# A change to a kernel

A Trainium2 kernel in raw Bass. Each change is traced through the code before it is run; then its result is given, and at the end why.

## The kernel

This version passes the check below. Parts that the changes do not touch are left out, as marked.

~~~python
from contextlib import ExitStack
import concourse.bass as bass
from concourse import mybir
ALU = mybir.AluOpType
ACT = mybir.ActivationFunctionType
F32 = mybir.dt.float32
F32R = mybir.dt.float32r
U16 = mybir.dt.uint16
P = 128
HEADS, D = 16, 64
PAIRS = HEADS // 2
TOK = 512
CH = TOK // P
CHUNKS = TOK // D
AUG = D + 1
HALF = PAIRS // 2
EPS_ATTN = 1e-6
EPS_NORM = 1e-5
W0, W1, S0, S1, O0, O1 = range(6)
def by_dma(n):
    return n % PAIRS < PAIRS - 1 and n >= 3
def units_by_dma(n):
    return sum(by_dma(m) for m in range(n + 1))
def unit_fills(g, p, blocks):
    n = g * PAIRS + p
    keys = divmod(n + 3, PAIRS) if n + 3 < blocks * PAIRS else None
    queries = divmod(n + 2, PAIRS) if n + 2 < blocks * PAIRS else None
    more = g + 1 < blocks
    head, tail = [], []
    if p == 0:
        head, tail = [("V1", 0, g)], [("V1", 1, g)]
    if p in (1, 2):
        head = [("V1", p + 1, g)]
        if more:
            tail = [("xT", p - 1, g + 1)]
    if 3 <= p < PAIRS - 1 and more:
        head = [("V0", p - 3, g + 1)]
    if p in (3, 4):
        tail = [("leaf", p - 3, g)]
    if p in (5, 6) and more:
        tail = [("gate", p - 5, g + 1)]
    fills = [(("K", keys[1], keys[0]), W0)] if keys else []
    fills += [(name, S1) for name in head]
    if queries:
        fills.append((("Q", queries[1], queries[0]), S0))
    fills += [(name, W1) for name in tail]
    if p == PAIRS - 1:
        fills += [(("oT", p, g), W1), (("y", 0, g), O1), (("y", 1, g), S1)]
    elif not by_dma(n):
        fills.append((("oT", p, g), S1))
    return fills
FIRST = [(("xT", 0, 0), W0), (("xT", 1, 0), W1), (("V0", 0, 0), O1), (("V0", 1, 0), W0), (("tree", 0, 0), W1),
         (("V0", 2, 0), O1), (("K", 0, 0), W0), (("V0", 3, 0), O1), (("Q", 0, 0), W1), (("tree", 1, 0), O0),
         (("gate", 0, 0), S0), (("gate", 1, 0), S1), (("kT", 0, 0), W0), (("K", 1, 0), W0), (("Q", 1, 0), W1),
         (("kT", 1, 0), W0), (("K", 2, 0), W0)]
def attention_and_tree_layer(nc, x, Wq, bq, Wk, bk, Wv, bv, Wo, bo,
                             tree_Wq, routers, leaf_keys, leaf_values, Wout_w, Wout_b, out):
    batches, seq, hid = x.shape
    KT_ = hid // P
    PER_BATCH = seq // TOK
    BLOCKS = batches * PER_BATCH
    UNITS = BLOCKS * PAIRS
# ... lines 63 to 66 left out
    LT = leaves // P
    LEVEL_STEPS = 2 * depth + 1
    assert KT_ == 2 and LT == 2 and nodes == leaves - 1 and Wq.shape[1] == inner
    x_rows = x.rearrange("b (t c p) d -> (b t) p c d", c=CH, p=P)
    out_rows = out.rearrange("b (t c p) d -> (b t) p c d", c=CH, p=P)
    bank_of, count_of, uses = {}, {}, [0] * 6
    uses_before = {}
    def enter(fills):
        for name, bank in fills:
            uses[bank] += 1
            bank_of[name], count_of[name] = bank, uses[bank]
    enter(FIRST)
    for n in range(UNITS):
        uses_before[n] = list(uses)
        enter(unit_fills(n // PAIRS, n % PAIRS, BLOCKS))
    def is_first(n):
        return (n // PAIRS) % PER_BATCH == 0
    def is_last(n):
        return (n // PAIRS) % PER_BATCH == PER_BATCH - 1
    sums_after, total = {}, 0
    for n in range(UNITS):
        total += CHUNKS - (1 if is_last(n) else 0)
        sums_after[n] = total
    sums_after[-1] = 0
    with ExitStack() as ctx:
        def sb(name, shape, dt=F32):
            return ctx.enter_context(nc.sbuf_tensor(name, shape, dt))
        def sem(name):
            return ctx.enter_context(nc.semaphore(name))
        wq = sb("wq", [P, 2, KT_, inner], F32R)
        wk = sb("wk", [P, 2, KT_, inner], F32R)
        wv = sb("wv", [P, 2, KT_, inner], F32R)
        wo = sb("wo", [P, 2, PAIRS, hid], F32R)
        route = sb("route", [P, 2, KT_, leaves], F32R)
        tree_w = sb("tree_w", [P, 2, LT, hid], F32R)
        ident = sb("ident", [P, P])
# ... lines 103 to 109 left out
        y_buf = sb("y_buf", [P, CH, hid])
        xn = sb("xn", [P, CH, hid])
        stats = sb("stats", [P, CH, 6])
        mean_var = sb("mean_var", [P, CH, 2])
        rstd = sb("rstd", [P, CH])
        xnT = sb("xnT", [P, 2, 2, KT_, TOK], F32R)
        v_aug = sb("v_aug", [P, 2, CH, 2 * HALF * AUG])
        ffn_tok = sb("ffn_tok", [P, CH * leaves * 2 + CH * leaves // 2])
        gate = ffn_tok[:, 0:CH * leaves].rearrange("p (c n) -> p c n", c=CH)
        leaf_even = ffn_tok[:, CH * leaves:2 * CH * leaves].rearrange("p (c n) -> p c n", c=CH)
        leaf_odd = ffn_tok[:, 2 * CH * leaves:].rearrange("p (c n) -> p c n", c=CH)
        leafT = sb("leafT", [P, 2, LT, TOK], F32R)
        kT = sb("kT", [P, 2, TOK])
        qT = sb("qT", [P, 2, TOK])
        ex = sb("ex", [P, 2, TOK])
        k_tok = sb("k_tok", [P, CH, P])
        k_planes = sb("k_planes", [P, 2, TOK], U16)
        k_turned = sb("k_turned", [P, 2 * CH, P], U16)
        o_planes = leaf_odd.rearrange("p c n -> p (c n)").bitcast(U16).rearrange("p (s n) -> p s n", s=2)
        def o_turned(p):
            place = gate if p < HALF else xn
            return place[:, 2 * (p % 2):2 * (p % 2) + 2].rearrange("p c n -> p (c n)").bitcast(U16)\
                .rearrange("p (k f) -> p k f", f=P)
        aT = sb("aT", [P, 2, 2, CH, D])
        snaps = sb("snaps", [P, CHUNKS - 1, AUG])
        state = sb("state", [P, 2, PAIRS, AUG])
        o_tok = sb("o_tok", [P, 2, CH // 2, P])
        den = sb("den", [P, 2, CH])
        rden = sb("rden", [P, 2, CH])
        with nc.sbuf_tensor("stage", [P, 4, KT_ * inner], F32) as stage:
            pass
        with nc.sbuf_tensor("o_full", [P, 2, PAIRS, TOK], F32) as o_full:
            pass
        oT = sb("oT", [P, 2, PAIRS, TOK], F32R)
        def weight_halves(weights, staged, tiles, source):
            staged = staged.rearrange("p (t n) -> p t n", t=tiles)
            source = source.rearrange("(t p) n -> p t n", p=P)
            if tiles == KT_:
                at = [(slice(None), slice(None), slice(i * inner // 2, (i + 1) * inner // 2)) for i in range(2)]
            else:
                at = [(slice(None), slice(i * tiles // 2, (i + 1) * tiles // 2), slice(None)) for i in range(2)]
            return [(source[a], staged[a], weights[:, 0][a], weights[:, 1][a]) for a in at]
        halves = {}
        for j, (name, weights, tiles, source) in enumerate((("wv", wv, KT_, Wv), ("wk", wk, KT_, Wk),
                                                            ("wq", wq, KT_, Wq), ("wo", wo, PAIRS, Wo))):
            for i, parts in enumerate(weight_halves(weights, stage[:, j], tiles, source)):
                halves[f"{name}{i}"] = parts
        HI_ORDER = ["wv0", "wv1", "wk0", "wk1", "wq0", "wq1", "wo0", "wo1"]
        LO_VECTOR = ["wv0", "wk0", "wq0", "wo0", "wo1"]
        LO_POOL = ["wv1", "wk1", "wq1"]
        small = [ffn_tok[:, i * 2 * hid:(i + 1) * 2 * hid].rearrange("p (t n) -> p t n", t=2) for i in range(4)]
        routers_in, tree_wq_in, leaf_in, wout_in = small
        tree_cols = [xn[:, 0:2].rearrange("p c n -> p (c n)"), xn[:, 2:4].rearrange("p c n -> p (c n)"),
                     k_tok[:, :, :].rearrange("p c f -> p (c f)")]
        leafvT, woutT, routersT = [t.rearrange("p (t n) -> p t n", t=2) for t in tree_cols]
        def banks(name):
            return ctx.enter_context(nc.psum_tensor(name, [P, 2, 512], F32))
        w_pair, s_pair, o_pair, kv_pair = banks("w_pair"), banks("s_pair"), banks("o_pair"), banks("kv_pair")
        bank_at = [pair[:, i] for pair in (w_pair, s_pair, o_pair) for i in range(2)]
        def psum_of(name):
            return bank_at[bank_of[name]]
        LOADS, STORES = 3 * 16, 6 * 16
        loaded = {n: sem(f"{n}_loaded") for n in ("wv0", "wv1", "wk0", "wk1", "wq0", "wq1", "wo0", "wo1",
                                                  "small", "bias", "bv", "y_bias")}
        x_loaded = [sem("x0_loaded"), sem("x1_loaded")]
        x_consumed = sem("x_consumed")
        ident_ready = sem("ident_ready")
        consts_ready = sem("consts_ready")
# ... lines 178 to 192 left out
        xn_ready = sem("xn_ready")
# ... lines 194 to 211 left out
        o_turned_in = sem("o_turned_in")
        o_whole = sem("o_whole")
        o_low = sem("o_low")
        oT_hi = sem("oT_hi")
        leaf_step = sem("leaf_step")
        y_stored = sem("y_stored")
        def passes(lhs, rhs):
            return ((lhs(0), rhs(0)), (lhs(0), rhs(1)), (lhs(1), rhs(0)))
        def split_low(eng, name, done):
            _, staged, hi, lo = halves[name]
            eng.wait_ge(split_hi, HI_ORDER.index(name) + 1)
            eng.tensor_tensor(lo, staged, hi.bitcast(F32), ALU.subtract).then_inc(done, 1)
        hi_count, his = {}, 0
        for name in [("xT", 0, 0), ("xT", 1, 0), ("tree", 0, 0), ("tree", 1, 0)] + \
                [f for n in range(UNITS) for f, _ in unit_fills(n // PAIRS, n % PAIRS, BLOCKS) if f[0] in ("xT", "leaf")]:
            his += 1
            hi_count[name] = his
        exp_order = [f for f, _ in FIRST if f[0] in "KQ"] + \
            [f for n in range(UNITS) for f, _ in unit_fills(n // PAIRS, n % PAIRS, BLOCKS) if f[0] in "KQ"]
        exp_count = {f: i + 1 for i, f in enumerate(exp_order)}
        block = ctx.enter_context(nc.Block())
        @block.sync
        def _(sp):
            def load_block(g):
                dst, src, done = x_in[:, g % 2], x_rows[g], x_loaded[g % 2]
                sp.dma_start(dst[:, 0::2], src[:, 0::2]).then_inc(done, 16)
                sp.dma_start(dst[0:D, 1::2], src[D:P, 1::2]).then_inc(done, 16)
                sp.dma_start(dst[D:P, 1::2], src[0:D, 1::2]).then_inc(done, 16)
            load_block(0)
            for i, b in enumerate((bq, bk)):
                sp.dma_start(bias_rows[i * PAIRS:(i + 1) * PAIRS, :],
                             b.rearrange("(r n) -> r n", n=P)).then_inc(loaded["bias"], 16)
            sp.wait_ge(consts_ready, 1)
            sp.dma_start(routers_in[:, 0], routers[0:P, :]).then_inc(loaded["small"], 16)
            sp.dma_start(routers_in[0:nodes - P, 1], routers[P:nodes, :]).then_inc(loaded["small"], 16)
            for dst, src in ((tree_wq_in, tree_Wq), (leaf_in, leaf_values), (wout_in, Wout_w)):
                sp.dma_start(dst, src.rearrange("(t p) n -> p t n", p=P)).then_inc(loaded["small"], 16)
            def load(name):
                source, staged, _, _ = halves[name]
                sp.dma_start(staged, source).then_inc(loaded[name], 16)
            load("wv0")
            load("wv1")
            sp.dma_start(bv_all[:, :], bv.partition_broadcast(P)).then_inc(loaded["bv"], 16)
            for name in ("wk0", "wk1", "wq0", "wq1"):
                load(name)
            load_block(1)
            sp.dma_start(y_bias[:, 0], bo.partition_broadcast(P)).then_inc(loaded["y_bias"], 16)
            sp.dma_start(y_bias[:, 1], Wout_b.partition_broadcast(P)).then_inc(loaded["y_bias"], 16)
            load("wo0")
            load("wo1")
            def turn_keys(m):
                sp.wait_ge(k_apart, m - 1)
                if m > 2:
                    sp.wait_ge(k_whole, m - 2)
                sp.dma_start_transpose(k_turned[:, :, :], k_planes[:, :, :].rearrange("p s t -> p (s t)"))\
                  .then_inc(k_turned_in, 16)
            def turn_output(n):
                g, p = divmod(n, PAIRS)
                sp.wait_ge(o_apart, units_by_dma(n))
                if p == HALF and g + 1 < BLOCKS:
                    name = ("xT", 1, g + 1)
                    sp.wait_ge(drained[bank_of[name]], count_of[name])
                if n >= 5:
                    sp.wait_ge(o_whole, units_by_dma(n) - 2)
                sp.dma_start_transpose(o_turned(p), o_planes.rearrange("p s n -> p (s n)")).then_inc(o_turned_in, 16)
            def store(g):
                for i in range(2):
                    name = ("y", i, g)
                    sp.wait_ge(drained[bank_of[name]], count_of[name])
                    even, odd = 2 * i, 2 * i + 1
                    sp.dma_start(out_rows[g, :, even], y_buf[:, even]).then_inc(y_stored, 16)
                    sp.dma_start(out_rows[g, D:P, odd], y_buf[0:D, odd]).then_inc(y_stored, 16)
                    sp.dma_start(out_rows[g, 0:D, odd], y_buf[D:P, odd]).then_inc(y_stored, 16)
            turn_keys(2)
            for n in range(UNITS):
                g, p = divmod(n, PAIRS)
                if p == 0 and g:
                    store(g - 1)
                if by_dma(n):
                    turn_output(n)
                if n + 3 < UNITS:
                    turn_keys(n + 3)
                if p == 6 and g + 2 < BLOCKS:
                    sp.wait_ge(x_consumed, CH * (g + 1))
                    load_block(g + 2)
            store(BLOCKS - 1)
            sp.wait_ge(y_stored, STORES * BLOCKS)
        @block.gpsimd
        def _(pool):
            pool.memset(routers_in[:, 1], 0.0).then_inc(consts_ready, 1)
            pool.memset(ident[:, :], 0.0).then_inc(pool_step, 1)
            pool.wait_ge(pool_step, 1)
            pool.affine_select(out=ident[:, :], in_=ident[:, :], compare_op=ALU.not_equal, fill=1.0, base=0,
                               pattern=[[-1, P]], channel_multiplier=1).then_inc(ident_ready, 1)
            pool.memset(minus_half[:, :], -0.5).then_inc(pool_step, 1)
            def ones(half):
                heads = v_aug[:, half].rearrange("p c (h e) -> p c h e", e=AUG)
                pool.memset(heads[:, :, :, D:AUG].rearrange("p c h e -> p c (h e)"), 1.0)\
                    .then_inc(ones_ready, 1)
            def inverse_deviation(g):
                pool.wait_ge(moments_ready, g + 1)
                pool.tensor_scalar(rstd[:, :], mean_var[:, :, 1], EPS_NORM, None, ALU.add).then_inc(rstd_ready, 1)
                pool.wait_ge(rstd_ready, 2 * g + 1)
                pool.tensor_tensor(rstd[:, :], rstd[:, :], minus_half[:, :], ALU.pow).then_inc(rstd_ready, 1)
# ... lines 316 to 324 left out
            def mask(n):
                pool.wait_ge(s_copied, n + 1)
                for a in range(2):
                    part = aT[a * D:(a + 1) * D, n % 2].rearrange("p h c q -> p (h c) q")
                    pool.affine_select(out=part, in_=part, compare_op=ALU.is_ge, fill=0.0, base=0,
                                       pattern=[[0, 2 * CH], [1, D]], channel_multiplier=-1).then_inc(a_masked, 1)
                pool.wait_ge(a_masked, 2 * n + 2)
            def residual(g, c):
                if g:
                    pool.wait_ge(y_stored, STORES * g)
                pool.wait_ge(x_loaded[g % 2], LOADS * (g // 2 + 1))
                pool.tensor_tensor(y_buf[:, c], x_in[:, g % 2, c], y_bias[:, 0], ALU.add).then_inc(x_consumed, 1)
                pool.wait_ge(x_consumed, CH * g + c + 1)
            def gates(g):
                for i in range(2):
                    name = ("gate", i, g)
                    pool.wait_ge(drained[bank_of[name]], count_of[name])
                pool.tensor_scalar(gate, gate, 0.5, 0.5, ALU.mult, ALU.add).then_inc(leaf_step, 1)
            def level(l, g):
                n = 1 << l
                bufs = (leaf_even, leaf_odd)
                src, dst = bufs[l % 2], bufs[(l + 1) % 2]
                kids = dst[:, :, 0:2 * n].rearrange("p c (n k) -> p c n k", k=2)
                left, right = kids[:, :, :, 0], kids[:, :, :, 1]
                g_l = gate[:, :, n - 1:2 * n - 1]
                pool.wait_ge(leaf_step, g * LEVEL_STEPS + 2 * l + 1)
                if l == 0:
                    pool.tensor_copy(right, g_l).then_inc(leaf_step, 1)
                    pool.tensor_scalar(left, g_l, -1.0, 1.0, ALU.mult, ALU.add).then_inc(leaf_step, 1)
                    return
                pool.tensor_tensor(right, src[:, :, 0:n], g_l, ALU.mult).then_inc(leaf_step, 1)
                pool.wait_ge(leaf_step, g * LEVEL_STEPS + 2 * l + 2)
                pool.tensor_tensor(left, src[:, :, 0:n], right, ALU.subtract).then_inc(leaf_step, 1)
            RESIDUAL_AT = (1, 3, 4, 5)
            FIRST_LEVELS = {0: range(0, 5), 1: range(5, 7), 2: range(7, depth)}
            def take_apart(m):
                g, p = divmod(m, PAIRS)
                pool.wait_ge(drained[bank_of["K", p, g]], count_of["K", p, g])
                if m > 2:
                    pool.wait_ge(k_turned_in, 16 * (m - 2))
                pool.tensor_copy(k_planes[:, :, :], kT[:, m % 2].bitcast(U16).rearrange("p (t s) -> p s t", s=2))\
                    .then_inc(k_apart, 1)
                pool.wait_ge(k_apart, m - 1)
            def take_output_apart(n):
                k = units_by_dma(n)
                pool.wait_ge(o_normed, n + 1)
                if k > 1:
                    pool.wait_ge(o_turned_in, 16 * (k - 1))
                pool.tensor_copy(o_planes, o_tok[:, :, :, :].rearrange("p b t n -> p (b t n)").bitcast(U16)
                                 .rearrange("p (n s) -> p s n", s=2)).then_inc(o_apart, 1)
                pool.wait_ge(o_apart, k)
            def put_together(m):
                pool.wait_ge(k_turned_in, 16 * (m - 1))
                pool.wait_ge(kv_filled, m)
                pool.tensor_copy(k_tok[:, :, :].rearrange("p c f -> p (c f)").bitcast(U16)
                               .rearrange("p (n s) -> p s n", s=2),
                               k_turned[:, :, :].rearrange("p (s c) f -> p s (c f)", s=2)).then_inc(k_whole, 1)
                pool.wait_ge(k_whole, m - 1)
            mask(0)
            gates(0)
            pool.wait_ge(leaf_step, 1)
            take_apart(2)
            for n in range(UNITS):
                g, p = divmod(n, PAIRS)
                if n == 0:
                    inverse_deviation(1)
                    pool.wait_ge(rstd_ready, 4)
                if n + 1 < UNITS:
                    mask(n + 1)
                if n + 2 < UNITS:
                    put_together(n + 2)
                if by_dma(n):
                    take_output_apart(n)
                if n + 3 < UNITS:
                    take_apart(n + 3)
                if p in RESIDUAL_AT:
                    residual(g, RESIDUAL_AT.index(p))
                if n in FIRST_LEVELS:
                    for l in FIRST_LEVELS[n]:
                        level(l, 0)
                    pool.wait_ge(leaf_step, 2 * FIRST_LEVELS[n][-1] + 3)
                if p == PAIRS - 1 and g + 1 < BLOCKS:
                    gates(g + 1)
                    pool.wait_ge(o_turned_in, 16 * units_by_dma(n))
                    for l in range(depth):
                        if l == 4 and g + 2 < BLOCKS:
                            inverse_deviation(g + 2)
                            pool.wait_ge(rstd_ready, 2 * g + 6)
                        level(l, g + 1)
                    pool.wait_ge(leaf_step, (g + 2) * LEVEL_STEPS)
        @block.scalar
        def _(act):
            def split_high(name):
                _, staged, hi, _ = halves[name]
                act.wait_ge(loaded[name], 16)
                act.activation(hi, staged, ACT.Copy).then_inc(split_hi, 1)
            def high(name, dst, n_cols=TOK):
                act.wait_ge(filled[bank_of[name]], count_of[name])
                act.activation(dst, psum_of(name)[:, 0:n_cols], ACT.Copy).then_inc(hi_ready, 1)
            def exponential(name):
                kind, p, _ = name
                slot = 0 if kind == "K" else 1
                col = p + (PAIRS if kind == "K" else 0)
                act.wait_ge(filled[bank_of[name]], count_of[name])
                act.activation(ex[:, slot], psum_of(name), ACT.Relu, scale=-1.0, bias=neg_bias[:, col:col + 1])\
                   .then_inc(relu_ready, 1)
                act.wait_ge(relu_ready, exp_count[name])
                act.activation(ex[:, slot], ex[:, slot], ACT.Exp, scale=-1.0).then_inc(exp_ready, 1)
            def half_gates(name):
                i = name[1]
                act.wait_ge(filled[bank_of[name]], count_of[name])
                act.activation(gate[:, 2 * i:2 * i + 2, :].rearrange("p c n -> p (c n)"), psum_of(name),
                               ACT.Tanh, scale=0.5).then_inc(drained[bank_of[name]], 1)
            def copy_keys(name):
                act.wait_ge(filled[bank_of[name]], count_of[name])
                act.activation(k_tok[:, :, :].rearrange("p c f -> p (c f)"), psum_of(name), ACT.Copy)\
                   .then_inc(drained[bank_of[name]], 1)
            def high_of_output(name):
                _, p, g = name
                if g == 0 and p == 0:
                    act.wait_ge(split_lo, len(LO_VECTOR))
                    act.wait_ge(split_lo_pool, len(LO_POOL))
                act.wait_ge(filled[bank_of[name]], count_of[name])
                act.activation(oT[:, 0, p], psum_of(name), ACT.Copy).then_inc(oT_hi, 1)
            def put_output_together(n):
                g, p = divmod(n, PAIRS)
                k = units_by_dma(n)
                act.wait_ge(o_turned_in, 16 * k)
                act.activation(o_full[:, 1, p].bitcast(U16).rearrange("p (n s) -> p s n", s=2),
                               o_turned(p).rearrange("p (s k) q -> p s (k q)", s=2), ACT.Copy).then_inc(o_whole, 1)
            def high_of_turned(n):
                g, p = divmod(n, PAIRS)
                act.wait_ge(o_whole, units_by_dma(n))
                act.activation(oT[:, 0, p], o_full[:, 1, p], ACT.Copy).then_inc(oT_hi, 1)
            def copy_scores(n):
                act.wait_ge(s_filled, n + 1)
                act.activation(aT[:, n % 2].rearrange("p h c q -> p h (c q)"), s_pair[:, :, 0:CH * D],
                               ACT.Copy).then_inc(s_copied, 1)
            def copy_tree(i, src, dst):
                act.wait_ge(treeT_filled, i + 1)
                act.activation(dst, src, ACT.Copy).then_inc(treeT_ready, 1)
            copy_tree(0, bank_at[S0], tree_cols[2])
            split_high("wv0")
            for t in range(KT_):
                high(("xT", t, 0), xnT[:, 0, 0, t])
            split_high("wv1")
            act.wait_ge(route_filled, 1)
# ... lines 472 to 483 left out
            for i in range(2):
                half_gates(("gate", i, 0))
            copy_keys(("kT", 0, 0))
            split_high("wo0")
            exponential(("K", 1, 0))
            copy_scores(0)
            split_high("wo1")
            exponential(("Q", 1, 0))
            copy_keys(("kT", 1, 0))
            exponential(("K", 2, 0))
            for n in range(UNITS):
                if n + 1 < UNITS:
                    copy_scores(n + 1)
                turned = n and by_dma(n - 1)
                if turned:
                    put_output_together(n - 1)
                for name, _ in unit_fills(n // PAIRS, n % PAIRS, BLOCKS):
                    kind, i, g = name
                    if turned and kind != "K":
                        high_of_turned(n - 1)
                        turned = False
                    if kind in "KQ":
                        exponential(name)
                    elif kind == "oT":
                        high_of_output(name)
                    elif kind == "xT":
                        high(name, xnT[:, g % 2, 0, i])
                    elif kind == "leaf":
                        high(name, leafT[:, 0, i])
                    elif kind == "gate":
                        half_gates(name)
                if turned:
                    high_of_turned(n - 1)
        @block.vector
        def _(dve):
            def layer_norm(g):
                dve.wait_ge(x_loaded[g % 2], LOADS * (g // 2 + 1))
                for c in range(CH):
                    dve.bn_stats(stats[:, c], x_in[:, g % 2, c]).then_inc(stats_step, 1)
                for c in range(CH):
                    dve.wait_ge(stats_step, g * CH + c + 1)
                    last = dve.bn_aggr(mean_var[:, c], stats[:, c])
                last.then_inc(moments_ready, 1)
            def normalise(g):
                dve.wait_ge(moments_ready, g + 1)
                dve.wait_ge(rstd_ready, 2 * g + 2)
                if g == 1:
                    dve.wait_ge(filled[bank_of["tree", 1, 0]], count_of["tree", 1, 0])
                if g > 1:
                    dve.wait_ge(o_whole, units_by_dma((g - 1) * PAIRS - 2))
                for c in range(CH):
                    last = dve.tensor_scalar(xn[:, c], x_in[:, g % 2, c], mean_var[:, c, 0:1], rstd[:, c:c + 1],
                                             ALU.subtract, ALU.mult)
                last.then_inc(xn_ready, 1)
            def low(name, dst, hi, n_cols=TOK):
                dve.wait_ge(hi_ready, hi_count[name])
                dve.tensor_tensor(dst, psum_of(name)[:, 0:n_cols], hi.bitcast(F32), ALU.subtract)\
                   .then_inc(drained[bank_of[name]], 1)
            def phi(name):
                kind, p, b = name
                slot, dst = (0, kT[:, p % 2]) if kind == "K" else (1, qT[:, p % 2])
                col = p + (PAIRS if kind == "K" else 0)
                dve.wait_ge(exp_ready, exp_count[name])
                dve.scalar_tensor_tensor(out=dst, in0=psum_of(name), scalar=bias_one[:, col:col + 1],
                                         in1=ex[:, slot], op0=ALU.add, op1=ALU.max)\
                   .then_inc(drained[bank_of[name]], 1)
            def values(name):
                half, c, _ = int(name[0][1]), name[1], name[2]
                n = 2 * HALF * D
                dst = v_aug[:, half, c].rearrange("p (h e) -> p h e", e=AUG)[:, :, 0:D]
                dve.wait_ge(filled[bank_of[name]], count_of[name])
                dve.tensor_tensor(dst, psum_of(name).rearrange("p (h e) -> p h e", e=D),
                                  bv_all[:, half * n:(half + 1) * n].rearrange("p (h e) -> p h e", e=D), ALU.add)\
                   .then_inc(drained[bank_of[name]], 1)
            def low_of_output(name):
                _, p, g = name
                dve.wait_ge(oT_hi, g * PAIRS + p + 1)
                dve.tensor_tensor(oT[:, 1, p], psum_of(name), oT[:, 0, p].bitcast(F32), ALU.subtract)\
                   .then_inc(drained[bank_of[name]], 1)
            def output(name):
                i = name[1]
                dve.wait_ge(x_consumed, CH * (name[2] + 1))
                dve.wait_ge(filled[bank_of[name]], count_of[name])
                dve.tensor_tensor(y_buf[:, 2 * i:2 * i + 2], psum_of(name).rearrange("p (c d) -> p c d", d=hid),
                                  y_buf[:, 2 * i:2 * i + 2], ALU.add)\
                   .then_inc(drained[bank_of[name]], 1)
            def low_of_turned(n):
                g, p = divmod(n, PAIRS)
                dve.wait_ge(oT_hi, n + 1)
                dve.tensor_tensor(oT[:, 1, p], o_full[:, 1, p], oT[:, 0, p].bitcast(F32), ALU.subtract)\
                   .then_inc(o_low, 1)
            def norm(n):
                v = o_pair[:, :, 0:CH * AUG].rearrange("p b (t e) -> p b t e", e=AUG)
                dve.wait_ge(o_filled, n + 1)
                dve.tensor_scalar(den[:, :, :], v[:, :, :, D], EPS_ATTN, None, ALU.add).then_inc(den_step, 1)
                dve.wait_ge(den_step, 2 * n + 1)
                dve.reciprocal(rden[:, :, :], den[:, :, :]).then_inc(den_step, 1)
                dve.wait_ge(den_step, 2 * n + 2)
                if n and by_dma(n - 1):
                    dve.wait_ge(o_apart, units_by_dma(n - 1))
                dve.tensor_tensor(o_tok[:, :, :, :].rearrange("p b t (h e) -> p b (t h) e", e=D), v[:, :, :, 0:D],
                                  rden[:, :, :].unsqueeze(3).to_broadcast([P, 2, CH, D]), ALU.mult)\
                   .then_inc(o_normed, 1)
            def carry(n):
# ... lines 588 to 592 left out
                for c in range(CHUNKS):
                    added = kv_pair[:, c % 2, (c // 2) * AUG:(c // 2 + 1) * AUG]
                    if c == CHUNKS - 1 and is_last(n):
                        return
                    dst = state[:, g % 2, p] if c == CHUNKS - 1 else snaps[:, c]
                    if c == 0 and is_first(n):
                        dve.tensor_copy(dst, added).then_inc(sum_ready, 1)
                        continue
                    if c:
                        dve.wait_ge(sum_ready, done + c)
                    so_far = state[:, (g - 1) % 2, p] if c == 0 else snaps[:, c - 1]
                    dve.tensor_tensor(dst, added, so_far, ALU.add).then_inc(sum_ready, 1)
            layer_norm(0)
# ... lines 606 to 609 left out
            dve.tensor_scalar(bias_one[:, :], kv_pair[:, 1, 0:2 * PAIRS], 1.0, None, ALU.add).then_inc(bias_ready, 1)
            for t in range(KT_):
                low(("xT", t, 0), xnT[:, 0, 1, t], xnT[:, 0, 0, t])
            dve.wait_ge(route_hi, 1)
            dve.tensor_tensor(route[:, 1].rearrange("p t n -> p (t n)"), kv_pair[:, 0],
                              route[:, 0].bitcast(F32).rearrange("p t n -> p (t n)"), ALU.subtract)\
               .then_inc(route_ready, 1)
            dve.wait_ge(loaded["bv"], 16)
            values(("V0", 0, 0))
            values(("V0", 1, 0))
            split_low(dve, "wk0", split_lo)
            low(("tree", 0, 0), tree_w[:, 1, 0], tree_w[:, 0, 0], hid)
            values(("V0", 2, 0))
            split_low(dve, "wq0", split_lo)
            phi(("K", 0, 0))
            values(("V0", 3, 0))
            phi(("Q", 0, 0))
            low(("tree", 1, 0), tree_w[:, 1, 1], tree_w[:, 0, 1], hid)
            layer_norm(1)
            split_low(dve, "wo0", split_lo)
            phi(("K", 1, 0))
            split_low(dve, "wo1", split_lo)
            carry(0)
            phi(("Q", 1, 0))
            phi(("K", 2, 0))
            for n in range(UNITS):
                g, p = divmod(n, PAIRS)
                norm(n)
                if n + 1 < UNITS:
                    carry(n + 1)
                if n == 0:
                    normalise(1)
                turned = n and by_dma(n - 1)
                for name, _ in unit_fills(g, p, BLOCKS):
                    kind, i, b = name
                    if turned and kind not in ("K", "V0", "V1"):
                        low_of_turned(n - 1)
                        turned = False
                    if kind in "KQ":
                        phi(name)
                    elif kind == "oT":
                        low_of_output(name)
                        if p == PAIRS - 1 and g + 2 < BLOCKS:
                            layer_norm(g + 2)
                            normalise(g + 2)
                    elif kind in ("V0", "V1"):
                        values(name)
                    elif kind == "xT":
                        low(name, xnT[:, b % 2, 1, i], xnT[:, b % 2, 0, i])
                    elif kind == "leaf":
                        low(name, leafT[:, 1, i], leafT[:, 0, i])
                    elif kind == "y":
                        output(name)
                if turned:
                    low_of_turned(n - 1)
        @block.tensor
        def _(pe):
            waited = {}
            def until(signal, count):
                if waited.get(id(signal), 0) < count:
                    waited[id(signal)] = count
                    pe.wait_ge(signal, count)
            def split_product(dst, lhs, rhs, tiles, at_half=None, at_last=None):
                steps = [s for t in range(tiles) for s in passes(lambda a, t=t: lhs(a, t), lambda a, t=t: rhs(a, t))]
                for i, (l, r) in enumerate(steps):
                    if at_half and i == len(steps) // 2:
                        at_half()
                    if at_last and i == len(steps) - 1:
                        at_last()
                    last = pe.matmul(dst, l, r, start=i == 0, stop=i == len(steps) - 1)
                return last
            Y_TILES = list(range(PAIRS, PAIRS + LT)) + list(range(PAIRS))
            def output_rows(dst, i, g):
                for c in (2 * i, 2 * i + 1):
                    cols = slice(c * P, (c + 1) * P)
                    for t in Y_TILES:
                        if c == 0 and t in (0, PAIRS - 2):
                            until(o_low, units_by_dma(g * PAIRS + max(t, PAIRS - 3)))
                        if c == 0 and t == PAIRS - 1:
                            until(drained[bank_of["oT", t, g]], count_of["oT", t, g])
                        for j, (a, b) in enumerate(((0, 0), (0, 1), (1, 0))):
                            last = pe.matmul(dst[:, (c % 2) * hid:(c % 2 + 1) * hid],
                                             oT[:, a, t, tile_of_output(c)] if t < PAIRS else leafT[:, a, t - PAIRS, cols],
                                             wo[:, b, t] if t < PAIRS else tree_w[:, b, t - PAIRS],
                                             start=t == Y_TILES[0] and j == 0, stop=t == Y_TILES[-1] and j == 2)
                return last
            def tile_of_output(c):
                at = c % 2 * (CH // 2) + c // 2
                return slice(at * P, (at + 1) * P)
            def fill(name, at_half=None, at_last=None):
                kind, i, g = name
                bank, dst = bank_of[name], psum_of(name)
                if count_of[name] > 1:
                    until(drained[bank], count_of[name] - 1)
                if kind in "KQ":
                    wt = wk if kind == "K" else wq
                    last = split_product(dst, lambda a, t: wt[:, a, t, i * P:(i + 1) * P],
                                         lambda a, t: xnT[:, g % 2, a, t], KT_, at_half, at_last)
                elif kind in ("V0", "V1"):
                    half, n = int(kind[1]), 2 * HALF * D
                    last = split_product(dst, lambda a, t: xnT[:, g % 2, a, t, i * P:(i + 1) * P],
                                         lambda a, t: wv[:, a, t, half * n:(half + 1) * n], KT_, at_half, at_last)
                elif kind in ("xT", "leaf"):
                    src = xn if kind == "xT" else leaf_even
                    for c in range(CH):
                        to = dst[:, c * P:(c + 1) * P].rearrange("p (a q) -> p a q", a=2)
                        to = to[:, ::-1] if c % 2 else to
                        last = pe.transpose(to, src[:, c, i * P:(i + 1) * P], ident[:, :])
                elif kind == "gate":
                    for j in range(2):
                        c = 2 * i + j
                        last = split_product(dst[:, j * leaves:(j + 1) * leaves],
                                             lambda a, t: xnT[:, g % 2, a, t, c * P:(c + 1) * P],
                                             lambda a, t: route[:, a, t], KT_)
                elif kind == "tree":
                    for t in range(KT_):
                        last = pe.matmul(dst[:, 0:hid], leafvT[:, t, i * P:(i + 1) * P], woutT[:, t],
                                         start=t == 0, stop=t == KT_ - 1)
                elif kind == "kT":
                    for c in range(CH):
                        last = pe.transpose(dst[:, c * P:(c + 1) * P], kT[:, i, c * P:(c + 1) * P], ident[:, :])
                elif kind == "oT":
                    for c in range(CH):
                        last = pe.transpose(dst[:, tile_of_output(c)], o_tok[:, c % 2, c // 2], ident[:, :])
                else:
                    last = output_rows(dst, i, g)
                last.then_inc(filled[bank], 1)
            def until_drained(name):
                until(drained[bank_of[name]], count_of[name])
            def rows_of(i):
                return slice(i * D, (i + 1) * D)
            def scores(n, bank_free):
                p = n % PAIRS
                for t in range(CH):
                    for h in range(2):
                        if t == 0:
                            bank_free(h)
                        for a in range(2):
                            at = slice(t * P + a * D, t * P + (a + 1) * D)
                            last = pe.matmul(s_pair[rows_of(a), h, t * D:(t + 1) * D], kT[rows_of(h), p % 2, at],
                                             qT[rows_of(h), p % 2, at], start=True, stop=True)
                last.then_inc(s_filled, 1)
# ... lines 752 to 764 left out
            def output_at(t, h, a):
                at = (t // 2 * 2 + h) * AUG
                return o_pair[rows_of(a ^ t % 2), t % 2, at:at + AUG]
# ... lines 768 to 785 left out
            def from_chunk(n):
                p = n % PAIRS
                half = p // HALF
                for t2 in range(CH // 2):
                    for h in range(2):
                        off = (2 * (p % HALF) + h) * AUG
                        for t in (2 * t2, 2 * t2 + 1):
                            for a in range(2):
                                last = pe.matmul(output_at(t, h, a), aT[rows_of(a), n % 2, h, t],
                                                 v_aug[rows_of(a), half, t, off:off + AUG], start=False, stop=True,
                                                 skip_group_check=True)
                last.then_inc(o_filled, 1)
            def outer_products_when_ready(n):
                g, p = divmod(n, PAIRS)
                if n < 2:
                    until_drained(("kT", p, g))
                else:
                    until(k_whole, n - 1)
                outer_products(n)
            def scores_when_ready(n):
                g, p = divmod(n, PAIRS)
                def bank_free(h):
                    if n:
                        until(drained[(S0, S1)[h]], uses_before[n - 1][(S0, S1)[h]])
                    else:
                        until_drained(("gate", h, 0))
                if n:
                    until(s_copied, n)
                until_drained(("Q", p, g))
                scores(n, bank_free)
# ... lines 816 to 836 left out
            for src, dst in ((routers_in, bank_at[S0]), (leaf_in, bank_at[S1]), (wout_in, bank_at[O0])):
# ... lines 838 to 841 left out
                last.then_inc(treeT_filled, 1)
            until(xn_ready, 1)
            fill(("xT", 0, 0))
            fill(("xT", 1, 0))
            until(treeT_ready, 1)
            for i in range(KT_):
                for t in range(KT_):
                    last = pe.matmul(kv_pair[:, 0, i * leaves:(i + 1) * leaves], tree_wq_in[:, t, i * P:(i + 1) * P],
                                     routersT[:, t], start=t == 0, stop=t == KT_ - 1)
            last.then_inc(route_filled, 1)
            until(split_lo, LO_VECTOR.index("wv0") + 1)
            until_drained(("xT", 0, 0))
            until_drained(("xT", 1, 0))
            fill(("V0", 0, 0))
            fill(("V0", 1, 0))
            until(treeT_ready, 3)
            fill(("tree", 0, 0))
            fill(("V0", 2, 0))
            until(split_lo, LO_VECTOR.index("wk0") + 1)
            fill(("K", 0, 0))
            fill(("V0", 3, 0))
            until(split_lo, LO_VECTOR.index("wq0") + 1)
            fill(("Q", 0, 0))
            fill(("tree", 1, 0))
            until(route_ready, 1)
            fill(("gate", 0, 0))
            fill(("gate", 1, 0))
            until_drained(("K", 0, 0))
            fill(("kT", 0, 0))
            fill(("K", 1, 0))
            until(ones_ready, 2)
            until(bias_ready, 2)
            tiled(-1)
            fill(("Q", 1, 0))
            until_drained(("K", 1, 0))
            fill(("kT", 1, 0))
            fill(("K", 2, 0))
            until(split_lo_pool, len(LO_POOL))
            until(split_lo, len(LO_VECTOR))
            for n in range(UNITS):
                tiled(n)
                fills = unit_fills(n // PAIRS, n % PAIRS, BLOCKS)
                def normed():
                    until(o_normed, n + 1)
                def tail_ready():
                    for kind, i, g in (f for f, _ in fills):
                        if kind == "xT":
                            until(xn_ready, g + 1)
                        if kind == "leaf":
                            until(leaf_step, (g + 1) * LEVEL_STEPS)
                def masked():
                    if n + 1 < UNITS:
                        until(a_masked, 2 * n + 4)
                for name, bank in fills:
                    kind, i, g = name
                    if bank in (S0, S1) and n + 1 < UNITS:
                        until(s_copied, n + 2)
                    if kind in ("oT", "y"):
                        normed()
                    if kind == "V0" and i == 0:
                        for t in range(KT_):
                            until_drained(("xT", t, g))
                    if kind == "leaf":
                        tail_ready()
                    if kind == "y" and i == 0:
                        for t in range(LT):
                            until_drained(("leaf", t, g))
                    if kind == "Q":
                        fill(name, masked, normed)
                    elif kind in ("V0", "V1"):
                        fill(name, at_last=tail_ready)
                    else:
                        fill(name)
                normed()
                masked()
_INS = ['L0_attn_x', 'L0_attn_Wq', 'L0_attn_bq', 'L0_attn_Wk', 'L0_attn_bk', 'L0_attn_Wv', 'L0_attn_bv',
        'L0_attn_Wo', 'L0_attn_bo', 'L0_ffn_Wq', 'L0_ffn_routers', 'L0_ffn_leaf_keys', 'L0_ffn_leaf_values',
        'L0_ffn_Wout_w', 'L0_ffn_Wout_b']
def kernel(**inputs):
    import numpy as _np
    import concourse.bacc as _bacc
    from concourse import mybir as _mybir
    from concourse.bass_utils import run_bass_kernel_spmd as _run
    nc = _bacc.Bacc("TRN2", target_bir_lowering=False, num_devices=1)
    arrays, args = {}, []
    for name in _INS:
        a = _np.ascontiguousarray(inputs[name])
        arrays[f"in_{name}_dram"] = a
        args.append(nc.dram_tensor(f"in_{name}_dram", a.shape, _mybir.dt.from_np(a.dtype), kind="ExternalInput").ap())
    shape = inputs['L0_attn_x'].shape
    out = nc.dram_tensor("out_dram", shape, _mybir.dt.float32, kind="ExternalOutput").ap()
# ... lines 933 to 936 left out
~~~

## The check

Each version is built for the chip and then run in the instruction-level simulator with its race detector on. The run must end, and the outputs must be finite and agree with the reference within bounds. A version can fail by a data race, a semaphore race, a deadlock, NaN or inf, wrong values, a read of memory that it has not written, or a refusal by the build. The simulator fills memory that was never written with NaN and refuses most reads of bytes that still belong to an earlier tile.

## Change 1, to the kernel above

~~~diff
--- before.py
+++ after.py
@@ -27,18 +27,25 @@
     queries = divmod(n + 2, PAIRS) if n + 2 < blocks * PAIRS else None
     more = g + 1 < blocks
     head, tail = [], []
-    if p == 0:
-        head, tail = [("V1", 0, g)], [("V1", 1, g)]
-    if p in (1, 2):
-        head = [("V1", p + 1, g)]
-        if more:
-            tail = [("xT", p - 1, g + 1)]
-    if 3 <= p < PAIRS - 1 and more:
-        head = [("V0", p - 3, g + 1)]
-    if p in (3, 4):
-        tail = [("leaf", p - 3, g)]
-    if p in (5, 6) and more:
-        tail = [("gate", p - 5, g + 1)]
+    if g == 0 and p < HALF - 1:
+        head, tail = (([("V1", 0, 0)], [("V1", 1, 0)]), ([("xT", 0, 1)], [("V1", 2, 0)]),
+                      ([("V1", 3, 0)], [("xT", 1, 1)]))[p]
+    elif p < 2:
+        head = [("xT", p, g + 1)] if more else []
+        tail = [("V1", p + 1, g)]
+    elif p == 2:
+        head = [("V1", 3, g)]
+        tail = [("gate", 0, g + 1)] if more else []
+    elif p in (3, 4):
+        head = [("leaf", p - 3, g)]
+        tail = [("V0", p - 3, g + 1)] if more else []
+    elif p == 5 and more:
+        head = [("gate", 0, 1)] if g == 0 else []
+        tail = [("V0", 2, g + 1)]
+    elif p == 6 and more:
+        head, tail = [("V0", 3, g + 1)], [("gate", 1, g + 1)]
+    elif p == PAIRS - 1 and more:
+        head = [("V1", 0, g + 1)]
     fills = [(("K", keys[1], keys[0]), W0)] if keys else []
     fills += [(name, S1) for name in head]
     if queries:
@@ -287,13 +294,13 @@
                 g, p = divmod(n, PAIRS)
                 if p == 0 and g:
                     store(g - 1)
+                if p == PAIRS - 1 and g + 2 < BLOCKS:
+                    sp.wait_ge(x_consumed, CH * (g + 1))
+                    load_block(g + 2)
                 if by_dma(n):
                     turn_output(n)
                 if n + 3 < UNITS:
                     turn_keys(n + 3)
-                if p == 6 and g + 2 < BLOCKS:
-                    sp.wait_ge(x_consumed, CH * (g + 1))
-                    load_block(g + 2)
             store(BLOCKS - 1)
             sp.wait_ge(y_stored, STORES * BLOCKS)
         @block.gpsimd
@@ -355,7 +362,7 @@
                 pool.tensor_tensor(right, src[:, :, 0:n], g_l, ALU.mult).then_inc(leaf_step, 1)
                 pool.wait_ge(leaf_step, g * LEVEL_STEPS + 2 * l + 2)
                 pool.tensor_tensor(left, src[:, :, 0:n], right, ALU.subtract).then_inc(leaf_step, 1)
-            RESIDUAL_AT = (1, 3, 4, 5)
+            RESIDUAL_AT = {2: (0, 1), PAIRS - 2: (2, 3)}
             FIRST_LEVELS = {0: range(0, 5), 1: range(5, 7), 2: range(7, depth)}
             def take_apart(m):
                 g, p = divmod(m, PAIRS)
@@ -391,14 +398,14 @@
                     pool.wait_ge(rstd_ready, 4)
                 if n + 1 < UNITS:
                     mask(n + 1)
+                if by_dma(n):
+                    take_output_apart(n)
                 if n + 2 < UNITS:
                     put_together(n + 2)
-                if by_dma(n):
-                    take_output_apart(n)
                 if n + 3 < UNITS:
                     take_apart(n + 3)
-                if p in RESIDUAL_AT:
-                    residual(g, RESIDUAL_AT.index(p))
+                for c in RESIDUAL_AT.get(p, ()):
+                    residual(g, c)
                 if n in FIRST_LEVELS:
                     for l in FIRST_LEVELS[n]:
                         level(l, 0)
@@ -499,11 +506,11 @@
                     put_output_together(n - 1)
                 for name, _ in unit_fills(n // PAIRS, n % PAIRS, BLOCKS):
                     kind, i, g = name
-                    if turned and kind != "K":
-                        high_of_turned(n - 1)
-                        turned = False
                     if kind in "KQ":
                         exponential(name)
+                        if kind == "Q" and turned:
+                            high_of_turned(n - 1)
+                            turned = False
                     elif kind == "oT":
                         high_of_output(name)
                     elif kind == "xT":
@@ -642,12 +649,12 @@
                 turned = n and by_dma(n - 1)
                 for name, _ in unit_fills(g, p, BLOCKS):
                     kind, i, b = name
-                    if turned and kind not in ("K", "V0", "V1"):
-                        low_of_turned(n - 1)
-                        turned = False
                     if kind in "KQ":
                         phi(name)
                     elif kind == "oT":
+                        if turned:
+                            low_of_turned(n - 1)
+                            turned = False
                         low_of_output(name)
                         if p == PAIRS - 1 and g + 2 < BLOCKS:
                             layer_norm(g + 2)
@@ -883,12 +890,18 @@
                 fills = unit_fills(n // PAIRS, n % PAIRS, BLOCKS)
                 def normed():
                     until(o_normed, n + 1)
-                def tail_ready():
-                    for kind, i, g in (f for f, _ in fills):
-                        if kind == "xT":
-                            until(xn_ready, g + 1)
-                        if kind == "leaf":
-                            until(leaf_step, (g + 1) * LEVEL_STEPS)
+                def until_inputs(name):
+                    kind, i, g = name
+                    if kind == "xT":
+                        until(xn_ready, g + 1)
+                    if kind == "leaf":
+                        until(leaf_step, (g + 1) * LEVEL_STEPS)
+                    if kind in ("V0", "gate"):
+                        for t in range(KT_):
+                            until_drained(("xT", t, g))
+                def others_ready():
+                    for name, _ in fills:
+                        until_inputs(name)
                 def masked():
                     if n + 1 < UNITS:
                         until(a_masked, 2 * n + 4)
@@ -898,18 +911,14 @@
                         until(s_copied, n + 2)
                     if kind in ("oT", "y"):
                         normed()
-                    if kind == "V0" and i == 0:
-                        for t in range(KT_):
-                            until_drained(("xT", t, g))
-                    if kind == "leaf":
-                        tail_ready()
+                    until_inputs(name)
                     if kind == "y" and i == 0:
                         for t in range(LT):
                             until_drained(("leaf", t, g))
-                    if kind == "Q":
+                    if kind == "K":
+                        fill(name, at_last=others_ready)
+                    elif kind == "Q":
                         fill(name, masked, normed)
-                    elif kind in ("V0", "V1"):
-                        fill(name, at_last=tail_ready)
                     else:
                         fill(name)
                 normed()
~~~

### Trace

1. Hunks in the diff's order.
   - `unit_fills`: new placement of `V0`, `V1`, `xT`, `leaf`, `gate` over banks S1 and W1.
   - `sync`: `load_block(g + 2)` moves from p=6 to p=7, before `turn_output`. It touches `x_in`, `x_consumed`, `x_loaded`.
   - `RESIDUAL_AT` becomes `{2: (0, 1), 6: (2, 3)}`. It touches `y_buf`, `x_consumed`.
   - `gpsimd`: `take_output_apart(n)` now precedes `put_together(n + 2)`. It touches `o_planes`, `k_tok`.
   - `scalar`: `high_of_turned(n - 1)` now follows the `Q` exponential, or else the whole fill loop. It touches `oT[:, 0]`, `oT_hi`.
   - `vector`: `low_of_turned(n - 1)` now runs before `low_of_output`, or after the loop. It touches `oT[:, 1]`, `o_low`.
   - `tensor`: `until_inputs` per fill, and `others_ready` inside the `K` fill.

2. New schedule, PAIRS = 8. For g=0: p0 has V1 0 and V1 1; p1 has xT 0 (block 1) and V1 2; p2 has V1 3 and xT 1 (block 1); p3 and p4 have leaf then V0 0/1; p5 has gate 0 and V0 2; p6 has V0 3 and gate 1; p7 has V1 0 of block 1. For g>=1 with a next block: p0 has xT 0 and V1 1; p1 has xT 1 and V1 2; p2 has V1 3 and, in the tail, `("gate", 0, g + 1)`; p3 to p7 follow as above, without gate 0 at p5. Each V1 chunk appears once per block, chunk 0 coming from the previous block's p7.

3. Does V1 0 at p7 overwrite `v_aug[:, 1, 0]` while unit 7 still reads it? `from_chunk(7)` reads it and increments `o_filled`. The vector loop runs `norm(n)`, with `dve.wait_ge(o_filled, n + 1)`, before `values(name)`, which settles that read. `V0 0` at p3 overwrites half 0 after the same wait for unit 3. The outer products' body is partly left out, and nothing is concluded from it.

4. Block load. At p=7 of g, `sp.wait_ge(x_consumed, CH * (g + 1))` needs 4(g+1) residuals. Pool issues two at p2 and two at p6, so it is satisfied without anything SP does at p7. `residual` waits `y_stored >= STORES * g`, and `store(g - 1)` is issued at p0. `layer_norm(g + 2)` on VectorE in unit p7 waits for the load, which SP reaches. No cycle appears here.

5. Pool swap. `take_output_apart(n)` waits `o_normed >= n + 1` and `16 * (k - 1)` on `o_turned_in`. `norm(n)` comes before the vector fills of unit n. The PE's work for unit n+1 needs `k_whole`, which Pool supplies afterwards, while `norm(n)` needs `o_filled` n+1 and, when `by_dma(n - 1)` holds, `o_apart` from Pool's earlier `take_output_apart(n - 1)`. This adds delay, with no cycle in the printed lines.

6. PE waits. `others_ready` before the last `K` matmul of unit 3 wants `leaf_step >= LEVEL_STEPS` and both xT banks of block 1 drained. Pool's unit 2 finishes the levels after `take_apart(5)`, whose K 5 is filled in unit 2. The xT fills are in units 1 and 2. Both come earlier, so the wait is met.

7. Does the moved gate fill collide with the turned output, if there are at least three blocks? At n=10 (g=1, p=2), ScalarE's `half_gates` writes `gate[:, 2 * i:2 * i + 2, :]` with i=0, that is `gate[:, 0:2]`. `by_dma(10)` holds. `o_turned(2)` takes `gate` because 2 < HALF, at `2 * (p % 2)` = 0: also `gate[:, 0:2]`.
   - SP issues that transpose after `o_apart >= units_by_dma(10)` and `o_whole >= units_by_dma(10) - 2`. Neither follows the Tanh.
   - ScalarE's Tanh waits only for `filled[W1]`. The PE fills it after `normed`, the same event that releases `take_output_apart(10)`.
   - The reader `put_output_together(10)` comes in unit 11, later than the Tanh on ScalarE's queue.

   Two writers of the same bytes are therefore unordered, and either order destroys live data: the gates or the turned output. The old code placed gate 0 at p5, after unit 3's turned data had been read in unit 4. The value of BLOCKS depends on input shapes that are not printed; the `g + 2 < BLOCKS` guards and the special case for g=0 suggest three or more.

8. Is there a fault that needs no block count? Follow `oT_hi` at n = UNITS-1 (p=7). `keys` and `queries` are both None and `more` is false, so the fills are oT, y, y. `by_dma(n - 1)` holds since n-1 has p=6, so `turned` is true.
   - ScalarE: `put_output_together(n - 1)`, then kind `oT` runs `high_of_output`, whose increment is number UNITS-1 of `oT_hi` (units 0 to UNITS-3 gave UNITS-2). No `Q` occurs, so `high_of_turned(n - 1)` runs only after the loop, as increment UNITS.
   - VectorE: at `oT`, `low_of_turned(n - 1)` waits `dve.wait_ge(oT_hi, n + 1)` with its own n equal to UNITS-2, that is UNITS-1. The increment of `high_of_output(UNITS-1)` meets it.
   - It then reads `oT[:, 0, 6]`, which `act.activation(oT[:, 0, p], o_full[:, 1, p], ACT.Copy)` is yet to write.

   The same instruction also reads `o_full[:, 1, 6]`. `o_whole` was raised by the copy ahead of `high_of_output` on ScalarE; the high half has no such cover. The old condition `kind != "K"` issued `high_of_turned` before the `oT` item, so the counts matched.

9. Could step 8 be a hang instead? `low_of_output` waits for UNITS, which arrives once `high_of_turned` completes. ScalarE waits on nothing from VectorE there, so the run goes on. In ordinary p7 units `Q` precedes `oT`, so their order holds. In unit UNITS-2 the fill list is empty and both engines use the trailing call, in matching order.

10. Weighing. Step 7 is met first, at unit 10, when a third block exists: a transpose DMA and a Tanh write one region with no ordering. Step 8 is certain for any block count: a VectorE read of `oT[:, 0, 6]` is unordered with its ScalarE write. The wrong increment meeting the wait comes from the same engine in queue order, so the conflict should show as a memory race. Wrong values would follow from either, but the race detector should report first. The forecast is a data race.

Verdict before the run: it fails with a data race (chance of passing: 3 in 100).

### Result

The version failed with a data race.

~~~text
RaceCondition: Single-core race (core 0)
WRITE(ffn_tok) without proper synchronization with prior op WRITE(ffn_tok) that updates o_turned_in to 112, but this WRITE only waited on o_turned_in >= 96. The prior op is SDMA packets on HWDGE queue of SP (qSPDynamicHW) engines 0,1,2,3,4,5,6,7,8,9,10,11,12,13,14,15 (#50 on engine 0).
Prior Instruction I-140 :  SP DmaTransposeAnt wait:S[o_whole]>=5 out=[dt.uint16@ffn_tok_set:[[5120, 128], [128, 8], [1, 128]]] in=[dt.uint16@ffn_tok_set+4096:[[5120, 128], [1, 1024]]] tile_src_rows=16 tile_src_cols=128  update:S[o_turned_in]+=16
Current Instruction I-4089 : ACT Activation wait:S[bank1_filled]>=15 out=[dt.float32@ffn_tok_set:[[2560, 128], [1, 512]]] in=[dt.float32@w_pair_set+512:[[1024, 128], [1, 512]], 0, 0.5, 0] func=ActivationFunctionType.Tanh  update:S[bank1_drained]++1
~~~

## Trying a fix

Step 7 names the fault: SP's transpose for n=10, raising o_turned_in to 112, and the gate 0 Tanh share gate[:, 0:2]. Turned outputs 2 and 3 need xn, after xT 1 drains. Step 8's late high half is mended too.

~~~diff
--- before.py
+++ after.py
@@ -135,5 +135,5 @@
         o_planes = leaf_odd.rearrange("p c n -> p (c n)").bitcast(U16).rearrange("p (s n) -> p s n", s=2)
         def o_turned(p):
-            place = gate if p < HALF else xn
+            place = gate if p < 2 else xn
             return place[:, 2 * (p % 2):2 * (p % 2) + 2].rearrange("p c n -> p (c n)").bitcast(U16)\
                 .rearrange("p (k f) -> p k f", f=P)
@@ -276,5 +276,5 @@
                 g, p = divmod(n, PAIRS)
                 sp.wait_ge(o_apart, units_by_dma(n))
-                if p == HALF and g + 1 < BLOCKS:
+                if (p == 2 or n == 3) and g + 1 < BLOCKS:
                     name = ("xT", 1, g + 1)
                     sp.wait_ge(drained[bank_of[name]], count_of[name])
@@ -513,4 +513,7 @@
                             turned = False
                     elif kind == "oT":
+                        if turned:
+                            high_of_turned(n - 1)
+                            turned = False
                         high_of_output(name)
                     elif kind == "xT":
~~~

Only turned outputs 0 and 1 now use gate, and ScalarE reads slot 0 before the early Tanh. From p=2, or n=3 at first, xn is free once xT 1 drains; o_whole still guards reuse of its two slots. The last unit raises oT_hi in matching order. The earlier drain wait follows fills already issued, so no cycle is seen. Left-out outer-product waits for the moved values remain the main risk. Chance of passing: 85 in 100.

The patched version passed the check.

The run bears out that the moved gate and the turned outputs no longer write the same bytes unordered; the patched version was not run on a chip. The patch cures the fault and keeps the schedule. "Turned outputs 2 and 3 need xn" is false for 3: its half, `gate[:, 2:4]`, is read in the next unit, before gate 1 at p=6. The price is an xT 1 wait from n=3 and p=2 on. No run tested the `high_of_turned` hunk alone.

## Why change 1 failed

The deciding rule comes from the code and the message: two writers of the same bytes on different queues need an order between them, and here the transpose and the Tanh have none. The Trainium skill's DMA page says landed data is known only from the full completion count. Formerly gate 0 sat at p=5, after `put_output_together(n - 1)` had read p=2's data in unit p=3 on the same ScalarE queue. A chip would be harmed too (not run): either the gates or the turned output is lost.

The trace in hindsight. Step 7 decided it, with the right unit, buffer and missing wait. The result settles its doubt about the block count: a block-2 gate exists, so there are at least three blocks. Step 8's second fault was not reached by the message. Its count holds in the code, and the patched version lacks that fault, since `high_of_turned(n - 1)` now comes before `high_of_output(name)` in the last unit. Step 5 rested partly on left-out lines: which PE work needs the `k_whole` supplied by `put_together(n + 2)` is only partly printed, in `outer_products_when_ready`.

To carry over. When a fill schedule is moved, list every buffer its drain writes under another name, and check that the alias's write and its reader are both ordered before the moved write, or that the alias's write is ordered after the last reader of the moved data. Where a shared counter orders two engines, recount the increments in the last unit, whose fill list is shorter.
